# A change to a kernel

A Trainium2 kernel in Tile. Each change is traced through the code before it is run; then its result is given, and at the end why.

## The inputs

From the reference program:

~~~python
kernel_name = 'mk_seq_preln_d4_jaxref_r8_cfc5b4'
~~~

The reference program's inputs, by name, type and shape:

~~~text
L0_attn_x: float32 [1, 2048, 128]
L0_attn_Wqkv: float32 [384, 128]
L0_attn_bqkv: float32 [384]
L0_attn_Wo: float32 [128, 128]
L0_attn_bo: float32 [128]
L0_ffn_w1: float32 [128, 512]
L0_ffn_b1: float32 [512]
L0_ffn_w2: float32 [512, 128]
L0_ffn_b2: float32 [128]
L1_attn_Wq: float32 [128, 16, 64]
L1_attn_bq: float32 [16, 64]
L1_attn_Wk: float32 [128, 16, 64]
L1_attn_bk: float32 [16, 64]
L1_attn_Wv: float32 [128, 16, 64]
L1_attn_bv: float32 [16, 64]
L1_attn_Wo: float32 [16, 64, 128]
L1_attn_bo: float32 [128]
L1_ffn_w_gate: int32 [384, 128]
L1_ffn_w_up: int32 [384, 128]
L1_ffn_w_down: int32 [128, 384]
L2_attn_Wp: float32 [128, 128]
L2_attn_bp: float32 [128]
L2_attn_Wq: float32 [128, 128]
L2_attn_bq: float32 [128]
L2_attn_Wk: float32 [128, 128]
L2_attn_bk: float32 [128]
L2_attn_Wv: float32 [128, 128]
L2_attn_bv: float32 [128]
L2_attn_Wo: float32 [128, 128]
L2_attn_bo: float32 [128]
L2_ffn_router_w: float32 [128, 8]
L2_ffn_router_b: float32 [8]
L2_ffn_expert_w: float32 [8, 128, 128]
L2_ffn_expert_b: float32 [8, 128]
L3_attn_Wk: float32 [32, 128]
L3_attn_Wv: float32 [32, 128]
L3_attn_Wq: float32 [32, 128]
L3_attn_Wo: float32 [128, 32]
L3_attn_ckw: float32 [32, 4]
L3_attn_ckb: float32 [32]
L3_attn_cvw: float32 [32, 4]
L3_attn_cvb: float32 [32]
L3_attn_cqw: float32 [32, 4]
L3_attn_cqb: float32 [32]
L3_attn_mW1: float32 [32, 32]
L3_attn_mW2: float32 [32, 32]
L3_attn_aW: float32 [32, 128]
L3_attn_ab: float32 [32]
L3_attn_eW: float32 [32, 128]
L3_attn_eb: float32 [32]
L3_attn_tW: float32 [32, 128]
L3_attn_tb: float32 [32]
L3_attn_norm_g: float32 [128]
L3_attn_gW: float32 [128, 128]
L3_attn_gb: float32 [128]
L3_ffn_gate_w: float32 [8, 128]
L3_ffn_gate_b: float32 [8]
L3_ffn_w1: float32 [8, 128, 176]
L3_ffn_b1: float32 [8, 176]
L3_ffn_w3: float32 [8, 128, 176]
L3_ffn_b3: float32 [8, 176]
L3_ffn_w2: float32 [8, 176, 128]
L3_ffn_b2: float32 [8, 128]
L3_ffn_sw1: float32 [128, 176]
L3_ffn_sb1: float32 [176]
L3_ffn_sw3: float32 [128, 176]
L3_ffn_sb3: float32 [176]
L3_ffn_sw2: float32 [176, 128]
L3_ffn_sb2: float32 [128]
~~~

## The kernel

This version passes the check below. Parts that the changes do not touch are left out, as marked.

~~~python
from contextlib import ExitStack
import numpy as np
import concourse.bass as bass
import concourse.tile as tile
from concourse import mybir
from concourse._compat import with_exitstack
from concourse.masks import make_identity
F32 = mybir.dt.float32
F32R = mybir.dt.float32r
I32 = mybir.dt.int32
BF = mybir.dt.bfloat16
AF = mybir.ActivationFunctionType
# ... lines 13 to 20 left out
def f32(ap):
    return ap.bitcast(F32)
def f32r(ap):
# ... lines 24 to 35 stand in the diff
        self.cur = None
        self.held = [None, None]
        self.bank = 0
# ... lines 39 to 53 stand in the diff
        except StopIteration:
            y = None
            s.gens.pop(0)
            if not s.gens:
                self.streams.remove(s)
        self.cur = None
        s.free = y == FREE
# ... lines 61 to 87 stand in the diff
        free = [(self.bank + 1 + i) % n for i in range(n) if self.held[(self.bank + 1 + i) % n] is None]
        if s is None:
            b = free[0]
        else:
            b = free[0] if free else s.bank
            if s.bank is not None:
                self.held[s.bank] = None
            s.bank = b
            self.held[b] = s
        self.bank = b
# ... lines 98 to 100 left out
    def more_banks(self, name):
        t = [self.ps_s.tile([128, 1024], F32, tag="s", name=f"{name}{i}") for i in range(2)]
        self.late = [t[i][:, 512 * k:512 * k + 512] for i in range(2) for k in range(2)]
        self.held += [None] * 4
    def fewer_banks(self):
        self.held = self.held[:2]
        self.bank = 0
    def split(self, hi, lo, src, act=False):
        nc = self.nc
        if act:
            nc.scalar.copy(hi, src)
        else:
            nc.vector.tensor_copy(hi, src)
        nc.vector.tensor_tensor(lo, src, f32(hi), ALU.subtract)
    def load_split(self, pool, stage, src, n, name, tag="wraw"):
        nc = self.nc
        hi = pool.tile([128, n], F32R, name=name + "_hi")
        lo = pool.tile([128, n], F32R, name=name + "_lo")
        for o in range(0, n, 512):
# ... lines 120 to 122 left out
            self.split(hi[:, o:o + m], lo[:, o:o + m], raw[:, :m], act=True)
# ... lines 124 to 130 left out
    def g_ln(self, xt, n, pool, hi, lo, xf=None, xbufs=1, act=True, q=""):
# ... lines 132 to 143 left out
        nc.gpsimd.tensor_tensor(rs[:, :n], rs[:, :n], self.cneg[:, :n], ALU.pow)
# ... lines 145 to 151 left out
        for i in range(n):
            nc.tensor.transpose(pt[:, i * 128:(i + 1) * 128], xh[:, i, :], self.ident)
        yield HOLD
        if xf is not None:
            nc.scalar.copy(xf[:, :w], pt[:, :w])
            nc.vector.tensor_copy(hi, pt[:, :w])
            nc.vector.tensor_tensor(lo, xf[:, :w], f32(hi), ALU.subtract)
        else:
            self.split(hi, lo, pt[:, :w], act=act)
        yield
    def setup(self):
# ... lines 163 to 165 left out
        self.ps_s = ctx.enter_context(tc.tile_pool(name="ps_s", bufs=2, space=PSUM))
        self.ps_o = ctx.enter_context(tc.tile_pool(name="ps_o", bufs=1, space=PSUM))
# ... lines 168 to 174 stand in the diff
        nc.vector.memset(self.cpos, 0.5)
        self.x2d = d.tile([N, D], F32, name="x2d")
# ... lines 177 to 183 left out
    def layer0(self):
        nc, tc, I = self.nc, self.tc, self.I
        with ExitStack() as c:
# ... lines 187 to 189 left out
            xd = I["x"].rearrange("(h p) d -> p h d", p=128)
# ... lines 191 to 195 left out
            wqkv = self.load_split(pw, p2, I["p0w"][:, 0:384], 384, "wqkv")
            P0 = pw.tile([128, 396], F32, name="P0")
            nc.sync.dma_start(P0, I["p0"])
# ... lines 199 to 263 left out
            def front(g):
                for i in range(4):
                    yield from front_head(g, i)
                yield from front_shift(g)
            vaug = []
            for i in range(2):
# ... lines 270 to 272 left out
                vaug.append(va)
# ... lines 274 to 285 left out
            qkz = {}
            def stacks(p):
# ... lines 288 to 293 stand in the diff
                    yield from stack_part(p, S, xs, u)
                yield from spread(p, S)
# ... lines 296 to 318 left out
            def post(p, hf, ob):
                g = p // 2
                if hf == 0:
                    at[p] = p2.tile([128, 2, 16, 8], F32, tag="at", name=f"at{p}")
                pt = self.pm(f"ot{p}_{hf}")
                for i in range(4):
                    nc.tensor.transpose(pt[:, i * 128:(i + 1) * 128], ob[:, i * 128:(i + 1) * 128], self.ident)
                yield HOLD
                rc = p2.tile([128, 4, 4], F32, tag="rc", name=f"rc{p}_{hf}")
                pv = pt.rearrange("p (c q d) -> p c q d", c=4, q=4)
                nc.vector.reciprocal(rc, pv[:, :, :, 8])
                for a in range(2):
                    dst = at[p][:, a].rearrange("p (hf r c) d -> p hf c r d", hf=2, r=2)[:, hf]
                    nc.vector.tensor_tensor(dst, pv[:, :, 2 * a:2 * a + 2, 0:8], rc[:, :, 2 * a:2 * a + 2].unsqueeze(3).to_broadcast([128, 4, 2, 8]), ALU.mult)
                yield
                if hf == 0:
                    return
                pt = self.pm(f"att{p}")
                aT = p2.tile([128, 256], F32, tag="aT", name=f"aT{p}", bufs=1)
                for a in range(2):
                    nc.tensor.transpose(pt[:, a * 128:(a + 1) * 128], at[p][:, a].rearrange("p j d -> p (j d)"), self.ident)
                yield HOLD
                nc.vector.tensor_copy(aT, pt[:, :256])
                yield
                po = self.pm(f"po{p}")
                for a in range(2):
                    nc.tensor.matmul(po[:, a * 128:(a + 1) * 128], aT[:, a * 128:(a + 1) * 128], woT, start=True, stop=True)
                yield HOLD
                if g not in x1:
                    x1[g] = x0[g]
                    nc.gpsimd.tensor_tensor(x1[g], x1[g], bo.unsqueeze(1).to_broadcast([128, 4, 128]), ALU.add)
# ... lines 350 to 356 stand in the diff
                yield from self.g_ln(xt, 4, self.q2, xh[:, 0], xh[:, 1], act=False)
                hT = self.q1.tile([128, 4, 512], F32, tag="f_h", name=f"f_h{g}")
                for ch in range(4):
                    ph = self.pm(f"ph{g}_{ch}")
                    self.mm3(ph, (w1[0][:, ch * 128:(ch + 1) * 128], w1[1][:, ch * 128:(ch + 1) * 128]), (xh[:, 0], xh[:, 1]))
                    yield HOLD
                    nc.vector.tensor_scalar(hT[:, ch, :], ph, b1[:, ch:ch + 1], None, ALU.add)
                    yield
                hf = hT.rearrange("p c t -> p (c t)")
                nc.scalar.activation(hf, hf, AF.Gelu)
                nc.gpsimd.tensor_tensor(xt, xt, b2.unsqueeze(1).to_broadcast([128, 4, 128]), ALU.add)
                for _ in range(4):
                    yield
                py = self.pm(f"py{g}")
                for i in range(4):
                    for ch in range(4):
                        nc.tensor.matmul(py[:, i * 128:(i + 1) * 128], hT[:, ch, i * 128:(i + 1) * 128], w2[:, ch, :], start=(ch == 0), stop=(ch == 3))
                    yield HOLD
                nc.vector.tensor_tensor(xt, py.rearrange("p (i d) -> p i d", i=4), xt, ALU.add)
                yield
                r = 512 * g + 1
                if g < 3:
                    nc.sync.dma_start(self.x2d[r:r + 512, :].rearrange("(i p) d -> p i d", p=128), xt)
                else:
                    nc.sync.dma_start(self.x2d[r:r + 384, :].rearrange("(i p) d -> p i d", p=128), xt[:, 0:3])
                    nc.sync.dma_start(self.x2d[r + 384:N, :], xt[0:127, 3, :])
                    nc.sync.dma_start(self.x2d[0:1, :], xt[127:128, 3, :])
                yield from self.l1_prep(g, xt)
                if g == ORDER[2]:
                    yield from self.bound1(3)
                if g == ORDER[3]:
                    yield from self.queries(2, self.x2T)
                    yield from self.queries(3, self.x3T)
            pend = []
            def flush():
                while pend:
                    pend.pop(0)()
            def attention(p, obs=None):
                qz, kz = qkz[p]
                va = vaug[p % 2]
                step = self.step if obs is None else (lambda: None)
                new = []
                O = {}
                def av(hf, t, E):
                    if t == 0:
                        O[hf] = (self.ps_o, self.ps_t)[hf].tile([128, 512], F32, tag="ot"[hf], name=f"O{p}_{hf}")
                    for a in range(2):
                        for r in range(2):
                            o = (a * 2 + r) * 32
                            nc.tensor.matmul(O[hf][o:o + 32, :], va[:, a, t, :], E[a][:, r * 512:(r + 1) * 512], start=(t == 0), stop=(t == 15), tile_position=(0, o))
                    if t == 15:
                        ob = obs[hf] if obs else p2.tile([128, 512], F32, tag="ob", name=f"ob{p}_{hf}")
# ... lines 409 to 415 stand in the diff
                        for a in range(2):
                            ps = self.ps_s.tile([128, 1024], F32, tag="s", name=f"s{p}_{hf}_{t}_{a}")
                            for r in range(2):
                                o = (a * 2 + r) * 32
                                nc.tensor.matmul(ps[:, r * 512:(r + 1) * 512], f32r(kz[o:o + 25, t, :]), f32r(qz[o:o + 25, 8 * hf + 4 * r:8 * hf + 4 * r + 4, :]), start=True, stop=True, tile_position=(o, 0))
                            e = p2.tile([128, 1024], F32, tag="E", name=f"E{p}_{hf}_{t}_{a}", bufs=5)
                            nc.scalar.activation(e, ps, AF.Exp, scale=ISQ8)
                            E.append(e)
# ... lines 424 to 426 left out
                        pend.append(lambda hf=hf, t=t, E=E: av(hf, t, E))
# ... lines 428 to 432 left out
            wqk = self.load_split(pw, p2, I["p0w"][:, 384:1408], 1024, "wqk")
            for _ in fr:
                pass
# ... lines 436 to 443 stand in the diff
                next(sp)
            for _ in front_shift(g0):
# ... lines 446 to 448 left out
            self.fewer_banks()
            for g in ORDER[1:]:
# ... lines 451 to 457 stand in the diff
            b1 = P1[:, 256:260]
# ... lines 459 to 477 stand in the diff
                            for a in range(2):
                                for r in range(2):
                                    o = (a * 2 + r) * 32
                                    h = 2 * pairs[k] + a
# ... lines 482 to 489 stand in the diff
        nc, tc = self.nc, self.tc
        with tc.tile_pool(name="rm", bufs=1) as pool, tc.For_i(0, 16, 1) as h:
# ... lines 492 to 495 left out
            for off, dst in ((0, qT), (8, kT)):
                for j in range(16):
                    pt = self.pm(f"rm_p{off}_{j}")
                    nc.tensor.transpose(pt[:8, :128], t[:, 0, j * 24 + off:j * 24 + off + 8], self.ident)
# ... lines 500 to 509 left out
            nc.tensor.transpose(pt[:16, :128], mm, self.ident)
# ... lines 511 to 513 left out
    def prep_pools(self, c):
# ... lines 515 to 518 left out
        nc.sync.dma_start(P2, self.I["p2"])
# ... lines 520 to 526 left out
        self.ready = [-1] * NG
        self.carry1 = self.q1.tile([128, 2, 1], F32R, name="carry1")
        self.x3T = self.q1.tile([128, 2, 513], F32R, name="x3T")
    def weights1(self):
        nc, I = self.nc, self.I
        for half in range(2):
            for k, (o, s) in enumerate(((1024, 1.0), (0, 0.125))):
# ... lines 534 to 539 stand in the diff
                self.split(w[:, 0], w[:, 1], raw)
                yield
                for j in range(2):
                    nc.sync.dma_start(self.WQK[4 * half:4 * half + 4, :, 2 * k + j, :].rearrange("q p c -> p q c"), f32(w)[:, j].rearrange("p (q c) -> p q c", q=4))
                yield
        for half in range(2):
# ... lines 546 to 551 stand in the diff
            nc.sync.dma_start(self.WV[half], f32(w))
            yield
# ... lines 554 to 584 left out
    def l1_prep(self, g, xt):
# ... lines 586 to 598 left out
        xq = (xT[:, 0, 0:512], xT[:, 1, 0:512])
        for hf in range(2):
# ... lines 601 to 606 stand in the diff
                o = slice(1 + 128 * i, 129 + 128 * i)
                self.mm3(pv, (xT[:, 0, o], xT[:, 1, o]), (f32r(wv[:, 0]), f32r(wv[:, 1])))
                yield HOLD
                vs = self.q2.tile([128, 512], F32, tag="kh", name=f"vs{g}_{i}_{hf}")
# ... lines 611 to 613 left out
            for p in range(4 * hf, 4 * hf + 4):
# ... lines 615 to 618 left out
                self.ready[g] = p
# ... lines 620 to 657 left out
    def general_attention(self):
        nc, tc, I = self.nc, self.tc, self.I
        att = self.dram.tile([N, 1024], F32, name="g_att")
        with tc.tile_pool(name="gp1", bufs=1) as p1:
            P3 = p1.tile([128, 1152], F32, name="g_P3")
            nc.sync.dma_start(P3, I["p3"])
            for hd in range(16):
# ... lines 665 to 679 left out
                with tc.For_i(0, 16, 1) as sc:
# ... lines 681 to 695 left out
                    nc.vector.reciprocal(m[:, 5:6], m[:, 4:5])
                    ET = p1.tile([128, 2048], F32, tag="g_ET", name=f"g_ET{hd}")
                    for t in range(4):
                        pt = self.pm(f"g_t{hd}_{t}")
                        for j in range(4):
                            o = 512 * t + 128 * j
                            nc.tensor.transpose(pt[:, 128 * j:128 * j + 128], E[:, o:o + 128], self.ident)
# ... lines 703 to 709 left out
            with tc.For_i(0, 16, 1) as sc:
# ... lines 711 to 715 left out
                for p in range(8):
                    pt = self.pm(f"g_at{p}")
                    nc.tensor.transpose(pt[:, :128], a[:, 0, 128 * p:128 * p + 128], self.ident)
# ... lines 719 to 724 left out
    def l1_block(self, b, seq, early=False):
        nc = self.nc
        p2 = self.a2
        r0, w = BLOCKS[b]
        nt, tt = w // 128, 512 // w
        g, qo = r0 // 512, r0 % 512
        x3 = p2.tile([128, 4, 128], F32, tag="x3", name=f"x3{b}")
        nc.sync.dma_start(x3[:, :nt], self.x2d[r0:r0 + w, :].rearrange("(i p) d -> p i d", p=128))
        nc.gpsimd.tensor_tensor(x3[:, :nt], x3[:, :nt], self.bo1.unsqueeze(1).to_broadcast([128, nt, 128]), ALU.add)
        S = {}
        def fin(p):
            s = S.pop(p)
            ob, es = s["ob"], s["es"].rearrange("p (a t s) -> p a t s", a=2, t=tt)
            dn = self.pm(f"dn{b}_{p}")
            for a in range(2):
                for k in range(tt):
                    nc.tensor.matmul(dn[64 * a:64 * a + 64, :w], self.ones, es[:, a, k], start=(k == 0), stop=(k == tt - 1), tile_position=(0, 64 * a))
            yield HOLD
            rc = p2.tile([128, 512], F32, tag="rc", name=f"rc1{b}_{p}", bufs=1)
            nc.vector.reciprocal(rc[:, :w], dn[:, :w])
            yield
            nc.vector.tensor_tensor(ob[:, :w], ob[:, :w], rc[:, :w], ALU.mult)
            yield
            yield
            acc = self.pm(f"acc{b}_{p}")
            for i in range(nt):
                nc.tensor.matmul(acc[:, 128 * i:128 * i + 128], ob[:, 128 * i:128 * i + 128], self.wo1[:, p, :], start=True, stop=True)
            yield HOLD
            nc.vector.tensor_tensor(x3[:, :nt], acc[:, :w].rearrange("p (i d) -> p i d", i=nt), x3[:, :nt], ALU.add)
        def av(p, ts, E):
# ... lines 755 to 758 left out
            for k, t in enumerate(ts):
                for a in range(2):
                    nc.tensor.matmul(s["O"][64 * a:64 * a + 64, :w], s["v"][t // 4][:, t % 4, 64 * a:64 * a + 64], Ev[:, a, k], start=(n + k == 0), stop=(n + k == 15), tile_position=(0, 64 * a))
# ... lines 762 to 765 left out
            elif m == 1:
                nc.vector.tensor_tensor(s["es"], s["E"], E, ALU.add)
            elif m + 1 == pool[0] if pool else False:
                s["E"] = E
            elif m in pool:
# ... lines 771 to 774 left out
                nc.vector.tensor_tensor(s["es"], s["es"], E, ALU.add)
            if n + tt == 16:
                s["ob"] = p2.tile([128, 512], F32, tag="on", name=f"on{b}_{p}")
# ... lines 778 to 785 stand in the diff
            if p not in S:
                qq = p2.tile([128, 3, 512], F32, tag="qq", name=f"qq{b}_{p}")
# ... lines 788 to 792 left out
                S[p] = dict(qq=qq, n=0, v={}, k={}, O=(self.ps_t if alt else self.ps_o).tile([128, 512], F32, tag="t" if alt else "o", name=f"O1{b}_{p}"),
                            es=p2.tile([128, 1024], F32, tag="es", name=f"es{b}_{p}"))
            s = S[p]
            qq = s["qq"]
            for t in ts:
                u = t // 4
                if u not in s["v"]:
                    while self.ready[u] < p:
                        self.turn()
                    kd = p2.tile([128, 2, 512], F32, tag="kd", name=f"kd{b}_{p}_{u}", bufs=3)
                    vt = p2.tile([128, 4, 128], F32, tag="vt", name=f"vt{b}_{p}_{u}", bufs=3)
# ... lines 804 to 806 left out
            ps = self.ps_s.tile([128, 2, 512], F32, tag="s", name=f"s1{b}_{p}_{ts[0]}")
            for k, t in enumerate(ts):
# ... lines 809 to 815 left out
                for a in range(2):
                    h = slice(64 * a, 64 * a + 64)
                    nc.tensor.matmul(ps[:, a, o], f32r(kd[h, a, c]), f32r(qq[h, 2, :w]), start=False, stop=True, tile_position=(64 * a, 0))
            E = p2.tile([128, 1024], F32, tag="E", name=f"E1{b}_{p}_{ts[0]}", bufs=5)
            nc.scalar.activation(E, ps.rearrange("p a s -> p (a s)"), AF.Exp, bias=self.nshift)
            self.step()
            if prev is not None:
# ... lines 823 to 826 left out
        self.drain_queue("fin")
        return x3
    def select(self, b, x3):
        nc = self.nc
        r0, w = BLOCKS[b]
        nt = w // 128
        xg = self.a2.tile([128, 4, 128], F32, tag="xg", name=f"xg{b}", bufs=1)
        nc.sync.dma_start(xg[:, :nt], self.x3g[r0:r0 + w, :].rearrange("(i p) d -> p i d", p=128))
        nc.vector.copy_predicated(x3[:, :nt], self.gmask.unsqueeze(2).to_broadcast([128, nt, 128]), xg[:, :nt])
    def layer1_on(self, prep):
        nc, tc, I = self.nc, self.tc, self.I
        with ExitStack() as c:
            pw = c.enter_context(tc.tile_pool(name="a1w", bufs=1))
            self.a2 = c.enter_context(tc.tile_pool(name="a1p2", bufs=2))
            P3 = pw.tile([128, 1152], F32, name="P3")
            nc.sync.dma_start(P3, I["p3"])
# ... lines 843 to 845 left out
            nc.vector.memset(self.ones, 1.0)
            self.tw = c.enter_context(tc.tile_pool(name="tw", bufs=1))
# ... lines 848 to 863 stand in the diff
            for b in range(len(BLOCKS)):
                self.select(b, x3)
                if getattr(self, "upto", 99) == 1:
# ... lines 867 to 885 stand in the diff
        nc.sync.dma_start(T, I["p4"])
        SC = float(np.float32(1.0 / 127.0))
        hi, lo = tw.tile([128, 768], F32R, name="wgu_hi"), tw.tile([128, 768], F32R, name="wgu_lo")
        self.WD = tw.tile([128, 384], F32, name="WD")
        for j in range(3):
# ... lines 891 to 896 stand in the diff
            yield
            if j < 2:
                nc.vector.tensor_scalar(wf[:, :384], wf[:, :384], SC, None, ALU.mult)
                self.split(hi[:, c], lo[:, c], wf[:, :384])
# ... lines 901 to 903 left out
        self.wgu = (hi, lo)
# ... lines 905 to 907 left out
        for nme, n in (("wp", 128), ("l2qkv", 384), ("we", 1024), ("kvq", 128), ("aet", 96), ("gW", 128)):
            hi, lo = tw.tile([128, n], F32R, name=nme + "_hi"), tw.tile([128, n], F32R, name=nme + "_lo")
            for c in range(0, n, 512):
# ... lines 911 to 916 stand in the diff
            split.append((hi, lo))
            o += n
        self.wp, self.wqkv, self.we, self.wkvq, self.waet, self.wg3 = split
        self.w13d = self.dram.tile([14, 128, 4, 128], F32, name="w13d")
        for q in range(0, 14, 2):
# ... lines 922 to 927 stand in the diff
            for s in range(2):
                for k in range(2):
# ... lines 930 to 940 left out
        ident = self.ident
# ... lines 942 to 945 left out
        for o in (64, 96):
            nc.gpsimd.tensor_copy(self.KI[:, :, o:o + 32], ident[0:32, 0:32].unsqueeze(1).to_broadcast([32, 4, 32]))
        nc.gpsimd.tensor_copy(self.QI[:, :, 64:96], ident[0:32, 0:32].unsqueeze(1).to_broadcast([32, 4, 32]))
        self.HI, self.EE = [], []
        for i in range(2):
# ... lines 951 to 954 left out
            self.EE.append(t2)
            for o in (64, 96):
                nc.gpsimd.tensor_copy(t[96:128, o:o + 32], ident[96:128, 96:128])
            self.HI.append(t)
# ... lines 959 to 961 left out
    def tail_setup(self):
# ... lines 963 to 965 left out
        st["s1"] = t2.tile([128, 32], F32, tag="stk1", name="stk1_init", bufs=3)
        st["s2"] = t2.tile([128, 32], F32, tag="stk2", name="stk2_init", bufs=3)
        st["w2n"] = t2.tile([64, 32], F32, tag="w2n", name="w2n_init")
        nc.gpsimd.memset(st["s1"], 0.0)
        nc.gpsimd.memset(st["s2"], 0.0)
        nc.gpsimd.tensor_copy(st["s1"][96:128, :], self.W("mW1T")[96:128])
        nc.gpsimd.tensor_copy(st["s2"][96:128, :], self.W("mW2T")[96:128])
        nc.gpsimd.tensor_copy(st["w2n"][32:64, :], self.W("mW2")[32:64])
    def tail(self, b, x3):
        r0, w = BLOCKS[b]
        for o in range(0, w, 256):
            yield from self.rotated(r0 + o, x3[:, o // 128:o // 128 + 2])
            for i0, n in SEGS[r0 + o]:
# ... lines 979 to 985 stand in the diff
        hi = self.t1.tile([128, 256], F32R, tag="xTh" + q, name=self.nm("xTh"), bufs=m)
        lo = self.t1.tile([128, 256], F32R, tag="xTl" + q, name=self.nm("xTl"), bufs=m)
        xf = self.t1.tile([128, 256], F32, tag="xTf" + q, name=self.nm("xTf")) if f else None
        return xf, hi[:, :w], lo[:, :w]
    def rotated(self, r0, x3):
        nc, p2 = self.nc, self.t2
        wgu, wd, xpT, xpw, x4d = self.wgu, self.wd, self.xpT, self.xpw, self.x4d
        _, hi, lo = self.xparts(2, "a")
        yield from self.g_ln(x3, 2, p2, hi, lo, q="a")
        h = p2.tile([128, 3, 256], F32, tag="big", name=f"h3_{r0}")
        for ch in range(3):
            pg = self.pm(f"pg{r0}_{ch}")
            for k in range(2):
                c = slice(384 * k + 128 * ch, 384 * k + 128 * ch + 128)
                self.mm3(pg[:, 256 * k:256 * k + 256], (wgu[0][:, c], wgu[1][:, c]), (hi, lo))
            yield HOLD
            th = p2.tile([128, 256], F32, tag="th", name=f"th{r0}_{ch}")
# ... lines 1003 to 1007 left out
        py = self.pm(f"pd{r0}")
# ... lines 1009 to 1012 left out
        nc.vector.tensor_tensor(x3, py[:, :256].rearrange("p (i d) -> p i d", i=2), x3, ALU.add)
        nc.sync.dma_start(x4d[r0:r0 + 256, :].rearrange("(i p) d -> p i d", p=128), x3)
        if r0 == 0:
            nc.sync.dma_start(x4d[N:N + 1, :], x3[0:1, 0, :])
        yield
        _, hi, lo = self.xparts(2, "a")
        yield from self.g_ln(x3, 2, p2, hi, lo, q="a")
        pp = self.pm(f"pxp{r0}")
        self.mm3(pp[:, :256], self.wp, (hi, lo))
# ... lines 1022 to 1046 left out
    def local_attention(self, r0, i0, n):
# ... lines 1048 to 1052 left out
        x5 = p2.tile([128, 2, 128], F32, tag="x5", name=f"x5_{i0}", bufs=9)
# ... lines 1054 to 1056 left out
        s = p1.tile([128, 2, 3, 16], F32, tag="s2", name=f"s2_{i0}")
# ... lines 1058 to 1131 left out
    def top1(self, i0, n, x5):
        nc, p2, we = self.nc, self.t2, self.we
        xf, hi, lo = self.xparts(n, "a", True)
        yield from self.g_ln(x5, n, p2, hi, lo, xf=xf, q="a")
        pr = self.pm(f"pr{i0}")
        for i in range(n):
            nc.tensor.matmul(pr[:, 8 * i:8 * i + 8], xf[:, 128 * i:128 * i + 128], self.W("rw"), start=True, stop=True)
# ... lines 1139 to 1171 left out
    def memory_in(self, i0, n, x6):
        nc, p1, p2 = self.nc, self.t1, self.t2
        st, HI, EE, KI, QI, ident = self.st, self.HI, self.EE, self.KI, self.QI, self.ident
# ... lines 1175 to 1178 left out
        _, hi, lo = self.xparts(n, "m")
        yield from self.g_ln(x6, n, p2, hi, lo, q="m")
# ... lines 1181 to 1190 left out
        kvq = p2.tile([128, 256], F32, tag="kvq", name=f"kvq{i0}")
# ... lines 1192 to 1212 left out
        cc = p2.tile([128, 256], F32, tag="cc", name=f"cc{i0}")
# ... lines 1214 to 1238 left out
        nc.vector.tensor_tensor_scan(cc[:, :w], dec[:, :w], ce[:, :w], 0.0, ALU.mult, ALU.add)
        yield
        R1 = p2.tile([128, 4, 64], F32, tag="R1", name=f"R1_{i0}")
        LK = p2.tile([128, 4, 64], F32, tag="LK", name=f"LK{i0}")
        for q in range(0, nch, 4):
# ... lines 1244 to 1249 left out
            nc.vector.tensor_tensor(R1[:, q:q + m, :], pv[:, :, 0:64], ch(cc)[:, q:q + m, :], ALU.mult)
            yield HOLD
            for o, src in ((0, ce), (32, cc)):
                nc.vector.tensor_tensor(LK[:, q:q + m, o:o + 32], pv[:, :, 64:96], ch(src)[:, q:q + m, 63:64].to_broadcast([128, m, 32]), ALU.mult)
            yield
        RT = p2.tile([32, 256], F32, tag="RT", name=f"RT{i0}")
        SQ = p2.tile([128, 4, 64], F32, tag="SQ", name=f"SQ{i0}")
        nc.gpsimd.tensor_tensor(SQ[0:32, :nch, :], ch(kvq[0:32]), ch(kvq[0:32]), ALU.mult)
        pgt = self.pm(f"pgt{i0}")
        for i in range(n):
            c = slice(128 * i, 128 * i + 128)
            self.mm3(pgt[:, c], (hi[:, c], lo[:, c]), self.wg3)
        yield HOLD
        gt = p2.tile([128, 2, 128], F32, tag="gt", name=f"gt{i0}")
        nc.vector.tensor_tensor(gt[:, :n], pgt[:, :w].rearrange("p (i d) -> p i d", i=n), self.W("gb").unsqueeze(1).to_broadcast([128, n, 128]), ALU.add)
        yield
        return kvq, ce, cc, R1, LK, SQ, RT, gt
    def memory(self, i0, n, x6, kvq, ce, cc, R1, LK, SQ, RT, gt):
        nc, p2 = self.nc, self.t2
        st, HI, EE, ident, sel4 = self.st, self.HI, self.EE, self.ident, self.W("sel4")
        nch = 2 * n
# ... lines 1271 to 1276 stand in the diff
            nm = f"_{i0}_{q}"
            pz = self.ps_t.tile([128, 512], F32, tag="t", name="pz" + nm)
            hI = HI[k]
            Z = pz[96:128, 0:64]
            nc.tensor.matmul(Z, s1[96:128, :], kvq[96:128, cs], start=True, stop=True, tile_position=(96, 96))
# ... lines 1282 to 1287 left out
            nc.vector.tensor_tensor(hI[96:128, 0:64], Z, sg[96:128], ALU.mult)
            yield FREE
            P = pz[32:64, 64:128]
            nc.tensor.matmul(P, s2[96:128, :], hI[96:128, 0:64], start=True, stop=True, tile_position=(96, 32))
            nc.vector.tensor_tensor(sp[96:128], Z, hI[96:128, 0:64], ALU.subtract)
            nc.vector.scalar_tensor_tensor(sp[96:128], sp[96:128], 1.0, sg[96:128], ALU.add, ALU.mult)
            nc.scalar.activation(SQ[64:96, q, :], hI[96:128, 0:64], AF.Square)
            yield FREE
            e = EE[k]
            nc.vector.tensor_tensor(e[32:64], P, kvq[32:64, cs], ALU.subtract)
            yield FREE
            dh = pz[96:128, 128:192]
            nc.tensor.matmul(dh, w2n[32:64, :], e[32:64], start=True, stop=True, tile_position=(32, 96))
# ... lines 1301 to 1304 left out
            nc.tensor.matmul(pz[:, 384:416], hI, ident[:, 96:128], start=True, stop=True)
            yield FREE
            nc.tensor.transpose(pz[0:64, 256:384], e, ident)
            nc.tensor.matmul(pz[0:64, 192:196], SQ[:, q, :], sel4, start=True, stop=True)
            LH = p2.tile([128, 64], F32, tag="LH", name="LH" + nm)
            for o, src in ((0, ce), (32, cc)):
# ... lines 1311 to 1318 left out
            nc.gpsimd.tensor_tensor(g[:, 1:2], g[:, 0:1], self.cneg[0:64, 0:1], ALU.pow)
            yield FREE
            nc.vector.tensor_scalar(g[:, 2:3], g[:, 1:2], 1.0, -0.2, ALU.min, ALU.mult)
            nc.vector.tensor_scalar(s1[0:64, :], pz[0:64, 352:384], g[:, 2:3], None, ALU.mult)
            nc.vector.tensor_scalar(s2[0:64, :], pz[0:64, 288:320], g[:, 2:3], None, ALU.mult)
            yield FREE
            nc.tensor.matmul(pz[64:128, 416:448], LK[:, q, :], s1, start=True, stop=True, tile_position=(0, 64))
            nc.tensor.matmul(pz[64:128, 448:480], LH, s2, start=True, stop=True, tile_position=(0, 64))
            nc.tensor.matmul(pz[32:64, 480:512], s2, LH[:, 32:64], start=True, stop=True, tile_position=(0, 32))
# ... lines 1328 to 1330 left out
            nw = p2.tile([64, 32], F32, tag="w2n", name="w2n" + nm)
            nc.vector.tensor_copy(n1[64:128, :], pz[64:128, 416:448])
# ... lines 1333 to 1343 stand in the diff
        nm = f"_{i0}_{q}"
        pr = self.pm("prt" + nm)
        z = pr[96:128, 0:64]
        nc.tensor.matmul(z, s1, R1[:, q, :], start=True, stop=True, tile_position=(0, 96))
        yield HOLD
        hq = p2.tile([128, 64], F32, tag="hq", name="hq" + nm)
        nc.scalar.activation(hq[96:128], z, AF.Tanh, scale=0.5)
        yield HOLD
        nc.vector.scalar_tensor_tensor(hq[96:128], hq[96:128], 1.0, z, ALU.add, ALU.mult)
        yield HOLD
        nc.tensor.matmul(pr[:, 64:128], hI[96:128, :], hq[96:128], start=True, stop=True, tile_position=(96, 0))
        yield HOLD
        R2 = p2.tile([128, 64], F32, tag="R2", name="R2" + nm)
        nc.vector.tensor_tensor(R2, pr[:, 64:128], cc[:, cs], ALU.mult)
        yield HOLD
        nc.tensor.matmul(pr[0:32, 128:192], s2, R2, start=True, stop=True, tile_position=(0, 0))
        yield HOLD
        nc.scalar.mul(RT[:, cs], pr[0:32, 128:192], 0.5)
        yield
    def top2(self, i0, n, x7, RT, gt):
# ... lines 1364 to 1368 left out
        for i in range(n):
            c = slice(128 * i, 128 * i + 128)
            nc.tensor.matmul(po[:, c], RT[:, c], self.W("l3wo")[0:32], start=True, stop=True)
# ... lines 1372 to 1377 left out
        nc.gpsimd.tensor_tensor(ss[:, :n], ss[:, :n], self.cneg[:, :n], ALU.pow)
        nc.vector.tensor_tensor(gt[:, :n], gt[:, :n], self.W("ng").unsqueeze(1).to_broadcast([128, n, 128]), ALU.mult)
# ... lines 1380 to 1387 left out
        xf, hi, lo = self.xparts(n, "e", True)
        yield from self.g_ln(x7, n, p2, hi, lo, xf=xf, q="e")
# ... lines 1390 to 1397 left out
        rw = p2.tile([128, 2, 9], F32, tag="rw", name=f"rw{i0}")
# ... lines 1399 to 1407 left out
        nc.vector.tensor_tensor(rw[:, :n, 0:8], oh[:, :n], en, ALU.mult)
        nc.vector.memset(rw[:, :n, 8:9], 1.0)
# ... lines 1410 to 1412 left out
        for i in range(n):
            nc.tensor.transpose(pt[:9, 128 * i:128 * i + 128], rw[:, i, :], self.ident)
# ... lines 1415 to 1420 left out
        yield HOLD
        nc.vector.tensor_tensor(x7[:, :n], x7[:, :n], pb[:, :w].rearrange("p (i d) -> p i d", i=n), ALU.add)
# ... lines 1423 to 1429 stand in the diff
        w2a, w2r = self.w2a, self.W("w2r")
        order = [c for q in qs for c in [9 + q, 2 * q] + ([2 * q + 1] if q < 4 else [])]
        pre = {}
# ... lines 1433 to 1438 left out
        def hidden(m, bcol, out):
# ... lines 1440 to 1442 left out
            for k in range(2):
                self.mm3(pa[:m, 256 * k:256 * k + w], (f32r(ws[:, 2 * k, :m]), f32r(ws[:, 2 * k + 1, :m])), (hi, lo))
# ... lines 1445 to 1457 left out
        for q in qs:
# ... lines 1459 to 1461 left out
            for j, ex in enumerate(es):
# ... lines 1463 to 1466 left out
                for i in range(n):
                    c = slice(128 * i, 128 * i + 128)
                    nc.tensor.matmul(po[:, c], ha[:, c], w2a[:, ex, :], start=True, stop=False)
                    nc.tensor.matmul(po[:, c], hb[rr, c], w2r[rr, 128 * q:128 * q + 128], start=False, stop=True, tile_position=(64 * j, 0))
                    yield HOLD
                for i in range(n):
                    c = slice(128 * i, 128 * i + 128)
                    nc.vector.scalar_tensor_tensor(x7[:, i, :], po[:, c], rw[:, i, ex:ex + 1], x7[:, i, :], ALU.mult, ALU.add)
                yield
        done.append(h)
        if len(done) == 2:
            nc.sync.dma_start(self.out[128 * i0:128 * (i0 + n), :].rearrange("(i p) d -> p i d", p=128), x7[:, :n])
# ... lines 1479 to 1486 stand in the diff
    def add(cls, **kw):
        for k, n in kw.items():
            cls.at[k] = (cls.total, n)
            cls.total += n
P4.add(bp=1, l2b=384, l2wo=128, l2bo=128, rw=8, rb=8, eb=128, cw=4, cb=1, aetb=1,
# ... lines 1492 to 1494 left out
def layers_kernel(ctx: ExitStack, tc: tile.TileContext, I, out: bass.AP, upto=99):
    k = Kern(ctx, tc, I, out)
# ... lines 1497 to 1506 left out
def bc(v):
    v = np.asarray(v).reshape(1, -1)
    return np.broadcast_to(v, (128, v.shape[1]))
def layouts(i):
    L = {}
    L["x"] = i["L0_attn_x"].reshape(N, D)
    sgn = np.ones((128, 1), np.float32)
    ml = np.zeros((128, 1), np.float32)
    W = i["L0_attn_Wqkv"]
    b = i["L0_attn_bqkv"]
    wqk = np.zeros((128, 8, 128), np.float32)
    bqk = np.zeros((128, 8), np.float32)
    for jj in range(2):
        for base, off, lo in ((0, 0, 16), (32, 8, 8)):
# ... lines 1521 to 1550 left out
    def put(name, a, r0=0):
# ... lines 1552 to 1563 left out
    kvq = ["k", "v", "q", "k"]
# ... lines 1565 to 1588 left out
        o, _ = P4.at["b" + n]
# ... lines 1590 to 1599 left out
    for r, col in ((0, 0), (32, 1), (96, 2), (64, 3)):
# ... lines 1601 to 1608 left out
def kernel(**inputs):
    import concourse.bacc as bacc
    from concourse.bass_utils import run_bass_kernel_spmd
    L = layouts({k: np.asarray(v) for k, v in inputs.items()})
    nc = bacc.Bacc("TRN2", target_bir_lowering=False, num_devices=1)
    I = {n: nc.dram_tensor(f"in_{n}_dram", a.shape, mybir.dt.from_np(a.dtype), kind="ExternalInput").ap() for n, a in L.items()}
# ... lines 1615 to 1619 left out
~~~

## The check

Each version is built for the chip and then run in the instruction-level simulator with its race detector on. The run must end, and the outputs must be finite and agree with the reference within bounds. A version can fail by a data race, a semaphore race, a deadlock, NaN or inf, wrong values, a read of memory that it has not written, or a refusal by the build. The simulator fills memory that was never written with NaN and refuses most reads of bytes that still belong to an earlier tile. Tile gives a tile its slot at its first write; tiles of one tag take their slots in the order in which the code first writes them, while other ready work may be reordered; a deadlock over slots is found when the kernel is built. The race detector takes semaphore waits and drains, with what follows from them, as order. Queue order serves between TensorE's matmuls and transposes, except in the row-tile case below; on another engine it does not order a compute instruction's write after an earlier compute instruction's read, whatever the distance. It also counts as data races, when nothing orders them, two engines on one PSUM bank and 32-partition quadrant, reads included; two matmuls from different row tiles of one tiling mode into one bank and quadrant; and two Pool instructions in which different Q7 cores both read or both write the same 16 partitions, the cores being counted from each operand's start partition. A wait on an engine's compute instruction covers its earlier compute instructions. Most reads of SBUF or PSUM bytes last written under another tensor's name are refused, padding included.

## Change 1, to the kernel above

~~~diff
--- before.py
+++ after.py
@@ -24,12 +24,32 @@
     return ap.bitcast(F32R)
 HOLD, FREE = 1, 2
 class Stream:
-    def __init__(self, gens, rate, queue):
-        self.gens, self.rate, self.queue = gens, rate, queue
-        self.credit, self.bank, self.free = 0.0, None, False
+    def __init__(self, gens, prio, queue):
+        self.gens, self.prio, self.queue = gens, prio, queue
+        self.ready, self.bank, self.free = 0.0, None, False
+class Engine:
+    def __init__(self, real, name, k):
+        self.real, self.name, self.k = real, name, k
+    def __getattr__(self, op):
+        f = getattr(self.real, op)
+        if op.startswith("dma"):
+            return f
+        def call(*a, **kw):
+            self.k.spend(self.name, op, a, kw)
+            return f(*a, **kw)
+        return call
+class Program:
+    def __init__(self, nc, k):
+        self.nc = nc
+        self.tensor, self.vector, self.scalar, self.gpsimd = (Engine(getattr(nc, e), e, k) for e in ("tensor", "vector", "scalar", "gpsimd"))
+    def __getattr__(self, name):
+        return getattr(self.nc, name)
 class Kern:
     def __init__(self, ctx, tc, I, out):
-        self.tc, self.nc, self.I, self.out = tc, tc.nc, I, out
+        self.tc, self.nc, self.I, self.out = tc, Program(tc.nc, self), I, out
+        self.clock = dict(tensor=0.0, vector=0.0, scalar=0.0, gpsimd=0.0)
+        self.now = 0.0
+        self.column = 0
         self.ctx = ctx
         self.uid = 0
         self.streams = []
@@ -39,15 +59,43 @@
     def nm(self, s):
         self.uid += 1
         return f"{s}_{self.uid}"
-    def add(self, gen, rate=1.0, queue=None):
+    def spend(self, engine, op, a, kw):
+        n = max([int(np.prod(x.shape[1:])) for x in a if hasattr(x, "shape")] + [1])
+        if engine == "tensor":
+            n = int(np.prod(a[0].shape[1:]))
+            col = kw.get("tile_position", (0, 0))[1]
+            fast = op == "matmul" and a[2].dtype == F32R and n >= 256
+            d = 25.0 if col != self.column else max(25.0, n * (1 if fast else 4) / 2.4)
+            self.column = col
+        elif engine == "vector":
+            d = 70.0 + n * (6.4 if op == "reciprocal" else 1.04)
+        elif engine == "scalar":
+            d = 60.0 + n * 0.83
+        else:
+            d = 100.0 + n * 2.1 + (500.0 if kw.get("op") == ALU.pow or ALU.pow in a else 0.0)
+        c, s = self.clock, self.cur
+        if s is not None:
+            start = s.ready
+        elif engine == "tensor":
+            start = c["scalar"] - 1000.0
+        else:
+            start = c["tensor" if engine == "scalar" else "scalar"]
+        c[engine] = max(c[engine], start) + d
+        if s is not None:
+            s.ready = c[engine] + LATENCY
+    def later(self, t=2200.0):
+        if self.cur is not None:
+            self.cur.ready = max(self.cur.ready, self.now + t)
+    def add(self, gen, queue, prio=1):
         for s in self.streams:
-            if queue is not None and s.queue == queue:
+            if s.queue == queue:
                 s.gens.append(gen)
                 return
-        self.streams.append(Stream([gen], rate, queue))
+        self.streams.append(Stream([gen], prio, queue))
+        self.streams[-1].ready = self.cur.ready if self.cur is not None else self.now
+    def can(self, s):
+        return s.bank is not None or s.free or any(h is None for h in self.held)
     def advance(self, s):
-        if s.bank is None and not s.free and all(h is not None for h in self.held):
-            return False
         self.cur = s
         try:
             y = next(s.gens[0])
@@ -61,27 +109,28 @@
         if y != HOLD and s.bank is not None:
             self.held[s.bank] = None
             s.bank = None
-        return True
     def step(self):
-        for s in list(self.streams):
-            s.credit = min(s.credit + s.rate, 3.0)
-            while s.credit >= 1.0 and s.gens and self.advance(s):
-                s.credit -= 1.0
+        self.now = max(self.now, self.clock["tensor"])
+        for s in sorted(self.streams, key=lambda s: s.prio):
+            if s.prio >= 5 and self.waiting("top") <= BEHIND:
+                continue
+            for _ in range(3):
+                if s not in self.streams or s.ready > self.now or self.clock["vector"] > self.now + 1500.0 or not self.can(s):
+                    break
+                self.advance(s)
     def turn(self):
-        for s in list(self.streams):
-            self.advance(s)
-    def drain(self, only=None):
-        while any(only is None or g in only for s in self.streams for g in s.gens):
+        self.now = max(self.now, self.clock["tensor"])
+        s = min((s for s in self.streams if self.can(s)), key=lambda s: (max(s.ready, self.now), s.prio))
+        self.now = max(self.now, s.ready)
+        self.advance(s)
+    def drain(self):
+        while self.streams:
             self.turn()
     def drain_queue(self, queue):
-        while any(s.queue == queue for s in self.streams):
+        while self.waiting(queue):
             self.turn()
     def waiting(self, queue):
         return sum(len(s.gens) for s in self.streams if s.queue == queue)
-    def rate(self, queue, rate):
-        for s in self.streams:
-            if s.queue == queue:
-                s.rate = rate
     def pm(self, name):
         s = self.cur
         n = len(self.held)
@@ -168,7 +217,7 @@
         self.ps_t = ctx.enter_context(tc.tile_pool(name="ps_t", bufs=1, space=PSUM))
         self.ps_m = ctx.enter_context(tc.tile_pool(name="ps_m", bufs=1, space=PSUM))
         self.ident = self.cst.tile([128, 128], F32, name="ident")
-        make_identity(nc, self.ident)
+        make_identity(tc.nc, self.ident)
         self.cneg = self.cst.tile([128, 4], F32, name="cneg")
         nc.vector.memset(self.cneg, -0.5)
         self.cpos = self.cst.tile([128, 16], F32, name="cpos")
@@ -288,6 +337,7 @@
                 g, q = p // 2, p % 2
                 xs = p2.tile([128, 2, 256], F32, tag="xs", name=f"xs{p}", bufs=1)
                 nc.sync.dma_start(xs, xTd[g][:, :, 256 * q:256 * q + 256])
+                self.later()
                 S = p1.tile([128, 8, 2, 128], F32R, tag="S", name=f"S{p}")
                 yield
                 for u in range(4):
@@ -350,7 +400,7 @@
                 xv = x1[g][:, 2 * (p % 2):2 * (p % 2) + 2, :]
                 nc.vector.tensor_tensor(xv, po[:, :256].rearrange("p (a d) -> p a d", a=2), xv, ALU.add)
                 if p % 2 == 1:
-                    self.add(ffn(g), 1.0, "ffn")
+                    self.add(ffn(g), "ffn", 2)
             def ffn(g):
                 xt = x1[g]
                 xh = self.q1.tile([128, 2, 512], F32R, tag="f_x", name=f"f_x{g}")
@@ -409,7 +459,7 @@
                         nc.vector.tensor_copy(ob, O[hf])
                         new.append(ob)
                         if p != pairs[0]:
-                            self.add(post(p, hf, ob), 1.0, "post")
+                            self.add(post(p, hf, ob), "post", 0)
                 for hf in range(2):
                     for t in range(16):
                         E = []
@@ -436,8 +486,8 @@
             self.more_banks("start")
             S = p1.tile([128, 8, 2, 128], F32R, tag="S", name="S_start")
             for gens in ([front_head(g0, 0), front_head(g0, 1)] + [stack_part(pairs[0], S, f32(xT0[g0])[:, :, 0:256], u) for u in range(4)], [front_head(g0, 2), front_head(g0, 3)]):
-                for g in gens:
-                    self.add(g)
+                for k, g in enumerate(gens):
+                    self.add(g, f"start{k}")
                 self.drain()
             sp = spread(pairs[0], S)
             for _ in range(4):
@@ -451,7 +501,7 @@
                 load_x(g)
                 for _ in front_norm(g):
                     pass
-                self.add(front(g), 3.0, "front")
+                self.add(front(g), "front", 0)
             P1 = self.q1.tile([128, 900], F32, name="P1")
             nc.sync.dma_start(P1, I["p1"])
             woT, bo = P1[:, 0:128], P1[:, 128:256]
@@ -459,19 +509,20 @@
             w2 = P1[:, 260:772].rearrange("p (c d) -> p c d", c=4)
             b2 = P1[:, 772:900]
             w1 = self.load_split(self.q1, p2, I["p1w"], 512, "w1")
-            self.add(self.weights1(), 0.5, "ffn")
+            self.add(self.weights1(), "ffn", 2)
             for i, p in enumerate(pairs):
                 if i + 1 < 8:
                     nxt = stacks(pairs[i + 1])
-                    self.add(nxt, 0.5)
+                    self.add(nxt, "stacks", 1)
                 obs = attention(p)
                 if i == 0:
                     self.drain_queue("front")
                 if i + 1 < 8:
-                    self.drain([nxt])
+                    self.drain_queue("stacks")
                 if i == 0:
                     flush()
                     rv = nc.values_load(fi[0:1, 0:1], min_val=0, max_val=1)
+                    clock = dict(self.clock)
                     with tc.If(rv > 0):
                         self.rowmax0(qkvd, m0, p1, p2)
                         for k in range(2):
@@ -482,8 +533,9 @@
                                     nc.sync.dma_start(qkz[pairs[k]][0][o + 24:o + 25], m0[h:h + 1, :].rearrange("a (j t) -> a j t", j=16))
                         attention(p, obs)
                         flush()
+                    self.clock = clock
                     for hf in range(2):
-                        self.add(post(p, hf, obs[hf]), 1.0, "post")
+                        self.add(post(p, hf, obs[hf]), "post", 0)
             flush()
             self.drain_queue("post")
     def rowmax0(self, qkvd, m0, p1, p2):
@@ -534,6 +586,7 @@
                 raw = self.q1.tile([128, 512], F32, tag="vs", name=self.nm("w1raw"))
                 w = self.q1.tile([128, 2, 512], F32R, tag="wvt", name=self.nm("w1s"))
                 nc.sync.dma_start(raw, I["p2w"][:, o + 512 * half:o + 512 * half + 512])
+                self.later()
                 yield
                 if s != 1.0:
                     nc.vector.tensor_scalar(raw, raw, s, None, ALU.mult)
@@ -546,6 +599,7 @@
             raw = self.q1.tile([128, 512], F32, tag="vs", name=self.nm("w1raw"))
             w = self.q1.tile([128, 2, 512], F32R, tag="wvt", name=self.nm("w1s"))
             nc.sync.dma_start(raw, I["p2w"][:, 2048 + 512 * half:2048 + 512 * half + 512])
+            self.later()
             yield
             self.split(w[:, 0], w[:, 1], raw)
             yield
@@ -601,6 +655,7 @@
             hc = slice(512 * hf, 512 * hf + 512)
             wv = self.q1.tile([128, 2, 512], F32, tag="wvt", name=f"wvt{g}_{hf}")
             nc.sync.dma_start(wv, self.WV[hf])
+            self.later()
             yield
             for i in range(4):
                 pv = self.pm(f"pv{g}_{i}_{hf}")
@@ -778,8 +833,7 @@
                 nc.scalar.copy(s["ob"][:, :w], s["O"][:, :w])
                 if pool:
                     nc.vector.tensor_tensor(s["es"], s["es"], s["esp"], ALU.add)
-                last = fin(p)
-                self.add(last, 1.0, "fin")
+                self.add(fin(p), "fin", 0)
         prev = None
         for p, ts in seq:
             rows = slice(128 * p, 128 * p + 128)
@@ -848,16 +902,17 @@
             t0, t1 = [12, 13, 14, 15] + list(range(8)), list(range(8, 12))
             seq = [(p, [t]) for ts in (t0, t1) for p in (0, 1) for t in ts]
             seq += [(p, [t]) for p in range(2, 8) for t in t0 + t1]
-            self.rate("ffn", RATE[0])
-            self.add(self.tail_weights(), RATE[0], "ffn")
+            self.add(self.tail_weights(), "ffn", 2)
             x3 = self.l1_block(0, seq, True)
             self.drain()
             for _ in self.bound1(4):
                 pass
             prep.close()
             rv = nc.values_load(self.gmask[0:1, 0:1], min_val=0, max_val=1)
+            clock = dict(self.clock)
             with tc.If(rv > 0):
                 self.general_attention()
+            self.clock = clock
             self.t1 = c.enter_context(tc.tile_pool(name="tp1", bufs=1))
             self.t2 = c.enter_context(tc.tile_pool(name="tp2", bufs=2))
             self.tail_setup()
@@ -867,19 +922,13 @@
                     r0, w = BLOCKS[b]
                     nc.sync.dma_start(self.out[r0:r0 + w, :].rearrange("(i p) d -> p i d", p=128), x3[:, :w // 128])
                 else:
-                    self.add(self.tail(b, x3), RATE[0], "tail")
+                    self.add(self.tail(b, x3), "tail", 2)
                 if b + 1 < len(BLOCKS):
                     m = 512 // BLOCKS[b + 1][1]
                     x3 = self.l1_block(b + 1, [(p, list(range(t, t + m))) for p in range(8) for t in range(0, 16, m)])
                 else:
                     self.more_banks("late")
-            k = 0
-            while self.streams:
-                k += 1
-                chain = any(s.queue in ("tail", "mem") for s in self.streams)
-                for s in list(self.streams):
-                    if not chain or not s.queue.startswith("top") or k % LATE == 0:
-                        self.advance(s)
+            self.drain()
     def tail_weights(self):
         nc, I, tw, q1, q2 = self.nc, self.I, self.tw, self.q1, self.q2
         T = self.T = tw.tile([128, P4.total], F32, name="T")
@@ -891,6 +940,7 @@
             raw = q1.tile([128, 512], I32, tag="vs", name=f"WI{j}")
             c = slice(384 * j, 384 * j + 384)
             nc.sync.dma_start(raw[:, :384], I["p5"][:, c])
+            self.later()
             yield
             wf = q2.tile([128, 512], F32, tag="kh", name=f"WF{j}") if j < 2 else self.WD
             nc.vector.tensor_copy(wf[:, :384], raw[:, :384])
@@ -911,6 +961,7 @@
                 m = min(512, n - c)
                 raw = q1.tile([128, 512], F32, tag="vs", name=self.nm(nme + "_raw"))
                 nc.sync.dma_start(raw[:, :m], I["p4w"][:, o + c:o + c + m])
+                self.later()
                 yield
                 self.split(hi[:, c:c + m], lo[:, c:c + m], raw[:, :m])
                 yield
@@ -922,6 +973,7 @@
             raw = q1.tile([128, 512], F32, tag="vs", name=f"raw13_{q}")
             sp = q1.tile([128, 2, 512], F32R, tag="wvt", name=f"sp13_{q}")
             nc.sync.dma_start(raw.rearrange("p (q j c) -> p q j c", q=2, j=2), I["p6"][:, q:q + 2])
+            self.later()
             yield
             self.split(sp[:, 0], sp[:, 1], raw)
             yield
@@ -979,7 +1031,7 @@
                 x5 = yield from self.local_attention(r0 + o, i0, n)
                 yield from self.top1(i0, n, x5)
                 m = yield from self.memory_in(i0, n, x5)
-                self.add(self.memory(i0, n, x5, *m), RATE[1], "mem")
+                self.add(self.memory(i0, n, x5, *m), "mem", 1)
     def xparts(self, n, q, f=False):
         w = 128 * n
         m = 2 if q == "e" else 1
@@ -1271,6 +1323,7 @@
         for q in range(nch):
             k = (2 * i0 + q) % 2
             while self.waiting("ret") > 1:
+                self.later(300.0)
                 yield FREE
             cs = slice(64 * q, 64 * q + 64)
             s1, s2, w2n = st["s1"], st["s2"], st["w2n"]
@@ -1333,11 +1386,12 @@
             nc.scalar.copy(n2[64:128, :], pz[64:128, 448:480])
             nc.scalar.copy(nw[32:64, :], pz[32:64, 480:512])
             st["s1"], st["s2"], st["w2n"] = n1, n2, nw
-            self.add(self.retrieve(i0, q, kvq, cc, R1, RT, s1, s2, hI), 1.0, "ret")
+            self.add(self.retrieve(i0, q, kvq, cc, R1, RT, s1, s2, hI), "ret", 3)
             yield FREE
         while self.waiting("ret"):
+            self.later(300.0)
             yield FREE
-        self.add(self.top2(i0, n, x6, RT, gt), RATE[2], "top")
+        self.add(self.top2(i0, n, x6, RT, gt), "top", 5)
     def retrieve(self, i0, q, kvq, cc, R1, RT, s1, s2, hI):
         nc, p2 = self.nc, self.t2
         cs = slice(64 * q, 64 * q + 64)
@@ -1423,7 +1477,7 @@
         yield
         done = []
         for h, qs in enumerate(([0, 2, 4], [1, 3])):
-            self.add(self.experts(h, qs, i0, n, x7, hi, lo, rw, done), RATE[2], f"top{h}")
+            self.add(self.experts(h, qs, i0, n, x7, hi, lo, rw, done), f"top{h}", 5)
     def experts(self, h, qs, i0, n, x7, hi, lo, rw, done):
         nc, p2 = self.nc, self.t2
         w = 128 * n
@@ -1479,8 +1533,8 @@
 BLOCKS = [(0, 512), (512, 512), (1024, 512), (1536, 256), (1792, 256)]
 SEGS = {0: [(0, 1)], 256: [(1, 2)], 512: [(3, 2)], 768: [(5, 2)], 1024: [(7, 2)], 1280: [(9, 2)], 1536: [(11, 2)], 1792: [(13, 2), (15, 1)]}
 ORDER = [3, 0, 1, 2]
-RATE = [0.7, 0.5, 0.5]
-LATE = 1
+LATENCY = 200.0
+BEHIND = 0
 class P4:
     at, total = {}, 0
     @classmethod
~~~

### Trace

1. The diff, in order.
- `Stream`: rate/credit become `prio` and `ready`.
- New `Engine`/`Program` wrap `nc` and call `spend` before each non-DMA instruction; `Kern` gains `clock`, `now`, `column`.
- `add` always takes a queue; the bank test moves from `advance` to `can`.
- `step`, `turn`, `drain`, `drain_queue` choose streams by modelled time; `rate` is removed.
- `make_identity` gets the raw `tc.nc`.
- `self.later()` follows several `dma_start` lines.
- Call sites get queues and priorities: front, post, fin 0; stacks, mem 1; ffn, tail 2; ret 3; top 5.
- `clock` is saved and restored around the two `tc.If` blocks.
- The LATE loop becomes `self.drain()`; `RATE`/`LATE` become `LATENCY`/`BEHIND`.
No tile shape, tag, `bufs` or operand changes. Only the order in which the code writes instructions changes.

2. Python legality of the wrapper. `Engine.__init__` stores `real`, `name`, `k` as instance attributes, so `__getattr__` fires only for ops. `dma*` returns the raw method. `nc.sync`, `nc.values_load` and the rest go through `Program.__getattr__`. In `spend`, `a[0].shape` needs a positional output, and every printed tensor call has one. `a[2].dtype` is evaluated only for `matmul`, where the third positional is the moving operand. `ALU.pow in a` compares each operand with an enum value. The body of `mm3` and other calls are left out, so their argument style is unseen.

3. Name clashes. `Kern.ready` is a list in `prep_pools`, while the new `ready` lives on `Stream`. `self.cur.ready` is a Stream's; `self.ready[u] < p` is the Kern's. They are separate objects. `Kern.column`, `now` and `clock` meet no printed method of the same name.

4. Can `turn` meet an empty `min`? `can(s)` is false only when every `held` entry is taken. An entry is taken only through `self.held[b] = s`, so its holder has `s.bank is not None` and passes `can`. A stream that ends gives y = None, and `if y != HOLD and s.bank is not None` releases its bank. An empty stream list is excluded by the loop conditions of `drain` and `drain_queue`. For `while self.ready[u] < p: self.turn()` the producers are the `ffn(g)` generators. Post adds all four before `drain_queue("post")` ends, and they queue before `tail_weights`. The stream exists for as long as some group is not ready.

5. Can a spinner hang the build? `memory` loops on `while self.waiting("ret") > 1`. It now calls `self.later(300.0)`, so its `ready` becomes now + 300, and `turn` picks by `max(s.ready, self.now)`. A "ret" stream has a finite `ready`, so it is chosen after a bounded number of spins. In `step` the inner loop breaks as soon as `s.ready > self.now`. No infinite loop.

6. `pm` with `s is None` uses `free[0]`. Callers outside streams are `rowmax0`, `general_attention` and `front_norm`. At `rowmax0` the fronts and stacks have been drained, post has not been added, and the remaining stream `weights1` prints no `pm`. `general_attention` follows `self.drain()`. `front_norm(g)` runs in the loop where `front` is only being added, with no step between. Banks are free each time.

7. The start phase. Six generators on `start0`..`start5` all have equal `ready` and `prio`. `min` takes the first of equals, so the first pass goes in list order; later passes go by cost. Six entries in `held` (2 + 4) cover six streams. Tile tracks the data they share.

8. Does reordering create races? Tile places the semaphores from the written order, PSUM bank pairs included, so changed order alone does not remove a wait. It can matter, for instance, in two ways: a consumer written before its producer, or a slot cycle. Producer order: `qkz` for `pairs[i+1]` is completed by `drain_queue("stacks")`, which replaces `drain([nxt])` and covers the same generator. `fin` is drained before `return x3`. `select` and the `tail` add come after that. `top2` is added only when `waiting("ret")` is 0, so `RT` has been written. The experts are added by `top2` itself after `rw`, `hi` and `lo`.

9. Slot order for early tags. `es` has 2 buffers: `es(p+2)` must come after `fin(p)`. `fin` is priority 0 and takes a few microseconds in the model (reciprocal 70 + 512·6.4 ≈ 3.3 µs), while one p takes 16 steps of about 1.5 µs. `ob` has 2 buffers: `post` is priority 0 and each half of attention gives 16 steps of nearly 2 µs. The posts of `pairs[0]` are added before the next attention begins. Both have room.

10. Tail: `kvq`, `cc`, `R1`, `LK` have 2 buffers. `memory_in(k+2)` must not be written before `memory(k)` is finished. "mem" has priority 1 against "tail" 2, and tail must pass `local_attention` and `top1` between segments, so mem usually leads. No line enforces it.

11. Top: `xparts(n, "e", True)` gives `hi`/`lo` 2 buffers, and `rw` also has 2. `top2(k+2)` writes the third `hi`; the experts of segment k must already be written. If not, `pt` of `g_ln` holds a PSUM bank until the `hi` slot frees, and a later expert tile on that bank closes a cycle. Is this reached? `step` skips experts while `waiting("top") <= BEHIND`, that is, while no top2 is queued. So experts(0) run mainly during top2(1), and again at the start of top2(2).

12. Testing that. While "top" is non-empty, `sorted` is stable, and `top0`/`top1`, created earlier, come before a newly created "top". They take banks first and advance up to 3 times a step. With two entries in `held`, top2 gets a bank only when the experts release one, so a window of top2 stretches as the experts progress. The `turn` loops at each block end ignore `BEHIND` and run ready experts too. In the final `drain` experts run by modelled time, against a memory chain of up to four long chunks a segment. The exact yield counts of `hidden` and `top2` are left out, so the margin cannot be closed; it looks sufficient but not enforced.

13. Weighing. No operand, space or producer fault shows. The one real danger is a slot deadlock from top2 passing the experts by two segments (step 11), with memory_in passing memory a lesser copy of it. Stable order and bank contention in `for s in sorted(self.streams, key=lambda s: s.prio)` make it less likely. The forecast is a pass, with deadlock the main alternative.

Verdict before the run: it passes the check (chance of passing: 60 in 100).

### Result

The version deadlocked.

~~~text
DeadlockException: Deadlock detected!
Tile x32_13104 (needed by I-13105, InstDMACopy from kernel.py::787) is waiting for a slot of tag 'x3' of pool 'a1p2' (bufs=2); all of that tag's slots are held by x30_7055, x31_11304.
Tile wst_780_16164 (needed by I-16165, InstDMACopy from kernel.py::1490) is waiting for a slot of tag 'wst0' of pool 'tp2' (bufs=2); all of that tag's slots are held by wst_752_15373, wst_753_15376.
Tile wst_792_16201 (needed by I-16202, InstDMACopy from kernel.py::1490) is waiting for a slot of tag 'wst1' of pool 'tp2' (bufs=2); all of that tag's slots are held by wst_756_15386, wst_757_15389.
Tile xg3_17431 (needed by I-17432, InstDMACopy from kernel.py::888) is waiting for a slot of tag 'xg' of pool 'a1p2' (bufs=1); all of that tag's slots are held by xg2_15446.
Tile pg256_2_652_13514 (needed by I-13515, InstMatmult from kernel.py::39) is waiting for a slot of tag 'm1' of pool 'ps_m' (bufs=1); all of that tag's slots are held by acc2_0_650_13452.
Tile es2_3_13991 (needed by I-14035, InstTensorTensor from kernel.py::39) is waiting for a slot of tag 'es' of pool 'a1p2' (bufs=2); all of that tag's slots are held by es2_1_13366, es2_2_13690.
Tile qq2_5_14524 (needed by I-14525, InstDMACopy from kernel.py::843) is waiting for a slot of tag 'qq' of pool 'a1p2' (bufs=2); all of that tag's slots are held by qq2_3_13986, qq2_4_14255.
Tile vt2_4_0_14262 (needed by I-14264, InstDMACopy from kernel.py::859) is waiting for a slot of tag 'vt' of pool 'a1p2' (bufs=3); all of that tag's slots are held by vt2_3_1_14046, vt2_3_2_14112, vt2_3_3_14180.
Tile E12_3_7_14105 (needed by I-14106, InstActivation from kernel.py::39) is waiting for a slot of tag 'E' of pool 'a1p2' (bufs=5); all of that tag's slots are held by E12_3_0_14001, E12_3_1_14016, E12_3_4_14054, E12_3_5_14072, E12_3_6_14085.
[cut]
~~~

## Trying a fix

Tag `x3` has two slots. The first write of `x32`, in `l1_block(2)`, needs the last use of `x30`; that use lies in `tail(0)`, whose second `rotated` call is written too late. `pg256_2`, part of that call, waits for `m1`, held by `acc2_0`; the add that reads `acc2_0` writes `x32`. That closes a cycle. The `es`, `qq`, `vt`, `E` and `xg` lines look like followers; the message is cut. The change set it off by replacing the tail's rate with `prio` 2 and modelled `ready` times, so nothing bounds its lag. The repair can finish `tail(b-1)` before block b+1, and waiting there leaves the new scheduler intact. Similar unbounded lags remain at `fin` against `es`, memory and `top2` against `memory_in`, and experts against `top2`.

~~~diff
--- before.py
+++ after.py
@@ -839,4 +839,5 @@
             rows = slice(128 * p, 128 * p + 128)
             if p not in S:
+                self.drain_queue("fin")
                 qq = p2.tile([128, 3, 512], F32, tag="qq", name=f"qq{b}_{p}")
                 qh = self.QHd[g][rows, qo:qo + w].rearrange("(a d) s -> d a s", a=2)
@@ -925,4 +926,6 @@
                     self.add(self.tail(b, x3), "tail", 2)
                 if b + 1 < len(BLOCKS):
+                    while self.waiting("tail") > 1:
+                        self.turn()
                     m = 512 // BLOCKS[b + 1][1]
                     x3 = self.l1_block(b + 1, [(p, list(range(t, t + m))) for p in range(8) for t in range(0, 16, m)])
@@ -1031,4 +1034,7 @@
                 x5 = yield from self.local_attention(r0 + o, i0, n)
                 yield from self.top1(i0, n, x5)
+                while self.waiting("mem") + self.waiting("top") > 1:
+                    self.later(300.0)
+                    yield
                 m = yield from self.memory_in(i0, n, x5)
                 self.add(self.memory(i0, n, x5, *m), "mem", 1)
@@ -1416,4 +1422,7 @@
         yield
     def top2(self, i0, n, x7, RT, gt):
+        while max(self.waiting("top0"), self.waiting("top1")) > 1:
+            self.later(300.0)
+            yield
         nc, p2 = self.nc, self.t2
         w = 128 * n
~~~

With at most one tail queued, `tail(0)` is written before `x32`, so `x30` can be released without anything from block 2. The other waits keep two-slot tiles at most two segments apart. Each waits only on earlier work, holds no bank while waiting, and `later` lets that work be chosen, so no spin is endless. The remaining risk is a left-out tag shared between streams, or a second cycle that the cut message hides. A pass is likelier than not. Chance of passing: 77 in 100.

The patched version passed the check.

The pass confirms that the slot cycle is gone, for the check; the patched version was not run on a chip. The patch cures the fault but orders more than needed: `waiting("tail") > 1` also waits for the `local_attention`, `top1` and `memory_in` calls that follow the second `rotated`, though the last reads of `x3` are in that `rotated`. None of the four waits was tested alone, so the run does not show that the other three were needed. Of these, `drain_queue("fin")` bounds `es` per p, not per segment. In layer 0, `post` against `ob` still rests on pace.

## Why change 1 failed

The check's text gives the rule: a tile takes its slot at its first write, and tiles of one tag are first written in the order of the code. Before the change only pace protected the tile of two blocks back: `RATE[0]` = 0.7 advances per step when a bank allowed.

On a chip. The build stops while the instructions are being ordered, so no program exists and nothing reaches a chip.

The trace in hindsight. No step visited `x3 = p2.tile([128, 4, 128], F32, tag="x3", name=f"x3{b}")`. Step 8 passed close, noting that `select` and the `tail` add follow `fin`, but never asked when the tail stops reading `x3`. Pool `a1p2` has `bufs=2`, `tail` of a 512-wide block reads `x3` in two `rotated` calls with a whole segment between them, and `l1_block(b + 1)` starts without waiting on "tail". That was enough to see that only pace keeps block 2 behind block 0's tail.

Step 11 described the right mechanism, a PSUM bank held behind a slot wait, but pinned it to the `hi` tiles of `top2`. The printed part of the message does not name those, and its `wst` waits in the experts are likely consequences. Steps 10 and 11 named orders that no line of the failing version enforces; the patched version enforces them, but no run showed that either was broken. Step 10's "must not be written before" is stricter than the rule: a release that is written later closes a cycle only if it needs something that itself waits for the new tile.

Step 9's 16 steps per p hold only for blocks 512 wide; with `m = 512 // 256 = 2` there are 8. In block 0 `seq` interleaves p = 0 and p = 1, so only about four steps, the last ones of p = 1, lie between the end of p = 0 and the start of p = 2. Step 8's "PSUM bank pairs included" is too wide, since between two TensorE instructions Tile keeps queue order only; that played no part here. Step 13 leaned on likelihood, and its "one real danger" was not the cycle that the message shows.

To carry over. When a change alters the pace at which interleaved pieces of code are written, list every tag whose tiles one piece reads and another first writes, whatever its number of slots. For each, outside `tc.If` and `tc.For_i`, find the line that makes the last use be written before the slot's next first write, or show that a last use written later waits for nothing that waits for that first write. A pace is neither.
